# A change to a kernel

A Trainium2 kernel in Tile. Each change is traced through the code before it is run; then its result is given, and at the end why.

## The inputs

The reference program's inputs, by name, type and shape:

~~~text
x: float32 [8, 112, 256]
ctx_512: float32 [8, 375, 128]
L0_attn_Wih_q: float32 [1024, 256]
L0_attn_Whh_q: float32 [1024, 256]
L0_attn_b_q: float32 [1024]
L0_attn_Wih_k: float32 [1024, 256]
L0_attn_Whh_k: float32 [1024, 256]
L0_attn_b_k: float32 [1024]
L0_attn_Wq1: float32 [64, 256]
L0_attn_bq1: float32 [64]
L0_attn_Wq2: float32 [1024, 64]
L0_attn_bq2: float32 [1024]
L0_attn_Wk1: float32 [64, 256]
L0_attn_bk1: float32 [64]
L0_attn_Wk2: float32 [256, 64]
L0_attn_bk2: float32 [256]
L0_attn_Wv: float32 [256, 256]
L0_attn_bv: float32 [256]
L0_attn_Wo: float32 [256, 1024]
L0_xattn_Wq: float32 [256, 256]
L0_xattn_bq: float32 [256]
L0_xattn_Wk: float32 [128, 256]
L0_xattn_bk: float32 [256]
L0_xattn_Wv: float32 [128, 256]
L0_xattn_bv: float32 [256]
L0_ffn_w_gate: int32 [768, 256]
L0_ffn_w_up: int32 [768, 256]
L0_ffn_w_down: int32 [256, 768]
L1_attn_Wq: float32 [256, 256]
L1_attn_bq: float32 [256]
L1_attn_Wk: float32 [256, 256]
L1_attn_bk: float32 [256]
L1_attn_Wv: float32 [256, 256]
L1_attn_bv: float32 [256]
L1_attn_Wo: float32 [256, 256]
L1_attn_bo: float32 [256]
L1_xattn_Wq: float32 [256, 256]
L1_xattn_bq: float32 [256]
L1_xattn_Wk: float32 [128, 256]
L1_xattn_bk: float32 [256]
L1_xattn_Wv: float32 [128, 256]
L1_xattn_bv: float32 [256]
L1_xattn_Wo: float32 [256, 256]
L1_xattn_bo: float32 [256]
L1_ffn_gate_w: float32 [9, 256]
L1_ffn_dyn_gate_w: float32 [8, 128, 256]
L1_ffn_dyn_up_w: float32 [8, 128, 256]
L1_ffn_dyn_down_w: float32 [8, 256, 128]
L1_ffn_sh_gate_w: float32 [1, 512, 256]
L1_ffn_sh_up_w: float32 [1, 512, 256]
L1_ffn_sh_down_w: float32 [1, 256, 512]
L2_attn_Wq: float32 [256, 1024]
L2_attn_Wk: float32 [256, 512]
L2_attn_Wv: float32 [256, 512]
L2_attn_Wo: float32 [1024, 256]
L2_xattn_ln1_g: float32 [256]
L2_xattn_ln1_b: float32 [256]
L2_xattn_ln2_g: float32 [256]
L2_xattn_ln2_b: float32 [256]
L2_xattn_a1_wq: float32 [16, 256, 32]
L2_xattn_a1_wk: float32 [16, 256, 32]
L2_xattn_a1_wv: float32 [16, 256, 32]
L2_xattn_a1_li1_w: float32 [512, 256]
L2_xattn_a1_li1_b: float32 [256]
L2_xattn_a1_lnx_g: float32 [256]
L2_xattn_a1_lnx_b: float32 [256]
L2_xattn_a1_lny_g: float32 [256]
L2_xattn_a1_lny_b: float32 [256]
L2_xattn_a1_ln3_g: float32 [256]
L2_xattn_a1_ln3_b: float32 [256]
L2_xattn_a1_li2_w: float32 [256, 1024]
L2_xattn_a1_li2_b: float32 [1024]
L2_xattn_a1_li3_w: float32 [1024, 256]
L2_xattn_a1_li3_b: float32 [256]
L2_xattn_a2_wq: float32 [16, 256, 32]
L2_xattn_a2_wk: float32 [16, 128, 32]
L2_xattn_a2_wv: float32 [16, 128, 32]
L2_xattn_a2_li1_w: float32 [512, 256]
L2_xattn_a2_li1_b: float32 [256]
L2_xattn_a2_lnx_g: float32 [256]
L2_xattn_a2_lnx_b: float32 [256]
L2_xattn_a2_lny_g: float32 [128]
L2_xattn_a2_lny_b: float32 [128]
L2_xattn_a2_ln3_g: float32 [256]
L2_xattn_a2_ln3_b: float32 [256]
L2_xattn_a2_li2_w: float32 [256, 1024]
L2_xattn_a2_li2_b: float32 [1024]
L2_xattn_a2_li3_w: float32 [1024, 256]
L2_xattn_a2_li3_b: float32 [256]
L2_ffn_w1_w: float32 [1024, 256]
L2_ffn_w1_s: float32 [1024]
L2_ffn_w2_w: float32 [1024, 256]
L2_ffn_w2_s: float32 [1024]
L2_ffn_h1_w: float32 [1024, 1024]
L2_ffn_h1_s: float32 [1024]
L2_ffn_h2_w: float32 [1024, 1024]
L2_ffn_h2_s: float32 [1024]
L2_ffn_w3_w: float32 [256, 1024]
L2_ffn_w3_s: float32 [256]
L3_attn_Wp: float32 [256, 40]
L3_attn_bp: float32 [40]
L3_attn_Wv: float32 [256, 256]
L3_attn_Wo: float32 [256, 256]
L3_xattn_Wq: float32 [256, 256]
L3_xattn_Wkv: float32 [512, 128]
L3_xattn_Wo: float32 [256, 256]
L3_ffn_gate_w: float32 [1024, 256]
L3_ffn_up_w: float32 [1024, 256]
L3_ffn_down_w: float32 [256, 1024]
L3_ffn_s_in: float32 [1]
L3_ffn_s_in_down: float32 [1]
~~~

## The kernel

This version passes the check below. Parts that the changes do not touch are left out, as marked.

~~~python
from contextlib import ExitStack
import numpy as np
import concourse.bass as bass
import concourse.tile as tile
from concourse import bass_isa, mybir
from concourse._compat import with_exitstack
F32 = mybir.dt.float32
I32 = mybir.dt.int32
BF16 = mybir.dt.bfloat16
AF = mybir.ActivationFunctionType
ALU = mybir.AluOpType
AX = mybir.AxisListType
ET = mybir.EngineType
PSUM = bass.MemoryType.PSUM
P = 128
S, NB, D = 112, 8, 256
T = S * NB
HT = T // 2
HB = NB // 2
CTX, CH, NCH, DC = 375, 125, 3, 128
# ... lines 21 to 24 left out
TINY = 1.1754944e-38
def _fm(w):
    k, n = w.shape
    return w.reshape(k // P, P, n).transpose(1, 0, 2).reshape(P, -1)
def _col(v):
    return v.reshape(-1, P).T
def _row(v):
    return np.broadcast_to(v[None, :], (P, v.shape[0]))
def _spread(w, hd=16, to=32):
    k = w.shape[0]
# ... lines 35 to 40 stand in the diff
    return np.moveaxis(a, 2, 0).reshape(1024, *w.shape[1:])
def _pairs(w):
    rest = w.shape[1:]
    return w.reshape(2, 2, 4, 64, *rest).swapaxes(1, 2).reshape(1024, *rest)
def _paths(w):
    k = w.shape[0]
    out = np.zeros((k, 8, 32), w.dtype)
    out[:, :, :10] = np.repeat(w.reshape(k, 8, 5), 2, axis=2)
    return out.reshape(k, 256)
def _down(w):
    return w.transpose(0, 2, 1).reshape(-1, D)
def _weights(inp):
# ... lines 53 to 55 left out
    blobs = [
        [("l0a_ih_q", _fm(_gates(a("Wih_q")).T))],
        [("l0a_hh_q", _fm(_gates(a("Whh_q")).T))],
        [("l0a_ih_k", _fm(_gates(a("Wih_k")).T))],
        [("l0a_hh_k", _fm(_gates(a("Whh_k")).T))],
        [("l0a_b_q", _row(_gates(a("b_q")))), ("l0a_b_k", _row(_gates(a("b_k"))))],
        [
            ("l0a_wq2", _pairs(a("Wq2")).T),
            ("l0a_wk2", a("Wk2").T),
            ("l0a_wq1", _fm(a("Wq1").T)),
            ("l0a_wk1", _fm(a("Wk1").T)),
            ("l0a_bv", _row(a("bv"))),
        ],
        [
            ("l0a_wv", _fm(a("Wv").T)),
            ("l0x_wq", _fm(xa("Wq"))),
            ("l0x_wk", xa("Wk")),
            ("l0x_wv", xa("Wv")),
            ("l0x_bv", _row(xa("bv"))),
        ],
        [("l0a_wo", _fm(a("Wo").T))],
    ]
    ints = [_fm(f("w_gate").T), _fm(f("w_up").T), _fm(f("w_down").T)]
    v0 = [
        ("l0a_bq1", a("bq1")[:, None]),
        ("l0a_bk1", a("bk1")[:, None]),
        ("l0a_bq2", _col(_pairs(a("bq2")))),
        ("l0a_bk2", _col(a("bk2"))),
        ("l0x_bq", _col(xa("bq"))),
        ("l0x_bk", _col(xa("bk"))),
    ]
    a, xa, f = g("L1_attn"), g("L1_xattn"), g("L1_ffn")
    gate = np.concatenate([f("dyn_gate_w").reshape(-1, D), f("sh_gate_w").reshape(-1, D)]).T
    up = np.concatenate([f("dyn_up_w").reshape(-1, D), f("sh_up_w").reshape(-1, D)]).T
    down = np.concatenate([_down(f("dyn_down_w")), _down(f("sh_down_w"))])
    blobs += [
# ... lines 92 to 98 stand in the diff
        [
            ("l1x_wq", _fm(_spread(xa("Wq")))),
            ("l1x_wk", _spread(xa("Wk"))),
            ("l1x_wv", xa("Wv")),
            ("l1x_bv", _row(xa("bv"))),
        ],
        [
            ("l1x_wo", _fm(_spread(xa("Wo").T).T)),
            ("l1x_bo", _row(xa("bo"))),
            ("l1f_router", _fm(f("gate_w").T)),
        ],
    ]
    for j in range(3):
        cols = slice(512 * j, 512 * j + 512)
        blobs.append([(f"l1f_gate{j}", _fm(gate[:, cols])), (f"l1f_up{j}", _fm(up[:, cols]))])
    for j in range(2):
# ... lines 115 to 121 stand in the diff
    a, xa, f = g("L2_attn"), g("L2_xattn"), g("L2_ffn")
    def heads(w):
        return w.transpose(1, 0, 2).reshape(w.shape[1], -1)
    blobs += [
        [("l2a_wq", _fm(a("Wq")))],
        [("l2a_wk", _fm(a("Wk"))), ("l2a_wv", _fm(a("Wv")))],
        [("l2a_wo", _fm(a("Wo")))],
        [
            ("l2x_ln1_g", _row(xa("ln1_g"))),
            ("l2x_ln1_b", _row(xa("ln1_b"))),
            ("a1_li1_b", _row(xa("a1_li1_b"))),
            ("a1_li3_b", _row(xa("a1_li3_b"))),
        ],
        [("a1_wq", _fm(heads(xa("a1_wq")))), ("a1_wk", _fm(heads(xa("a1_wk"))))],
        [("a1_wv", _fm(heads(xa("a1_wv")))), ("a1_li1", _fm(xa("a1_li1_w")))],
        [("a1_li2", _fm(xa("a1_li2_w")))],
        [("a1_li3", _fm(xa("a1_li3_w")))],
        [
            ("a2_wq", _fm(heads(xa("a2_wq")))),
# ... lines 141 to 143 left out
        [
            ("a2_li1", _fm(xa("a2_li1_w"))),
# ... lines 146 to 150 left out
        [("a2_li2", _fm(xa("a2_li2_w")))],
        [("a2_li3", _fm(xa("a2_li3_w")))],
# ... lines 153 to 165 left out
    blobs += [
        [
            ("l3a_wp", _fm(_paths(a("Wp")))),
            ("l3a_wv", _fm(a("Wv"))),
            ("l3a_wo", _fm(a("Wo"))),
        ],
        [
            ("l3x_wq", _fm(_spread(xa("Wq").T))),
            ("l3x_wk", _spread(wkv[:, :D])),
            ("l3x_wv", wkv[:, D:]),
            ("l2f_w3_s", _row(inp["L2_ffn_w3_s"])),
        ],
        [("l3x_wo", _fm(_spread(xa("Wo")).T))],
    ]
    raw = [_fm(f("gate_w")), _fm(f("up_w")), _fm(f("down_w"))]
    v3 = [
        ("l3a_bp", _col(_paths(a("bp")[None])[0])),
# ... lines 183 to 186 left out
def _constants():
    f32 = np.float32
    i = np.arange(S)
    le = (i[:, None] <= i[None, :]).astype(f32)
    d = i[:, None] - i[None, :]
    k = np.where(np.abs(d) <= 3, np.exp(-(d.astype(f32) ** 2) / f32(2.0 * 0.4**2)), 0).astype(f32)
    local = k / (k.sum(axis=-1, keepdims=True) + f32(1e-10))
    inv = (1.0 / 10000.0 ** (np.arange(0, 128, 2, dtype=f32) / f32(128))).astype(f32)
    ang = np.outer(inv, i.astype(f32)).astype(f32)
    cos, sin = np.cos(ang), np.sin(ang)
    row = np.arange(P) % 32
    depth = ((row // 2)[:, None] == np.arange(5)[None, :]) & (row < 10)[:, None]
    used = row < 10
# ... lines 200 to 205 stand in the diff
        ("le", le),
        ("gt", 1 - le),
        ("localT", f32(1.0 - 0.6) * local.T),
        ("cos", np.concatenate([cos, cos])),
# ... lines 210 to 215 stand in the diff
        ("p_off", np.where(used, row % 2, 0).astype(f32)[:, None]),
    ]
def _lay(parts, cols=None):
    at, where = 0, {}
    width = cols or sum(a.shape[1] for _, a in parts)
    out = np.zeros((P, width), np.float32)
    for name, a in parts:
        assert a.dtype == np.float32, name
        out[: a.shape[0], at : at + a.shape[1]] = a
        where[name] = (at, *a.shape)
        at += a.shape[1]
    assert at <= width
    return out, where, at
def _pack(inp):
    blobs, ints, raw, vec = _weights(inp)
    laid = [_lay(b, COLS) for b in blobs]
    where = {n: (i, *w) for i, (_, ws, _) in enumerate(laid) for n, w in ws.items()}
# ... lines 233 to 245 left out
class _Ring:
    def __init__(self, nc, pool, src, where, used):
        self.nc, self.pool, self.src, self.where, self.used = nc, pool, src, where, used
        self.tiles, self.dead = [], 0
# ... lines 250 to 260 left out
    def __call__(self, name, k=None):
        i, at, rows, cols = self.where[name]
# ... lines 263 to 265 left out
class _Kernel:
    def __init__(self, ctx, tc, args, plan):
# ... lines 268 to 271 left out
        self.small = ctx.enter_context(tc.tile_pool(name="small", bufs=4))
        ring = ctx.enter_context(tc.tile_pool(name="ring", bufs=NBUF))
# ... lines 274 to 285 left out
        self.xn = pool.tile([P, NB, D], F32, tag="xn", name="xn")
        self.xnT = pool.tile([P, 2, T], F32, tag="xnT", name="xnT")
        self.ident = self.c("ident")
    def c(self, name):
        at, rows, cols = self.cw[name]
        return self.cst[:rows, at : at + cols]
    def v(self, name, i=0):
        at, rows, _ = self.vw[name]
        return self.vec[:rows, at + i : at + i + 1]
    def t(self, pool, shape, tag, dt=F32):
        self.n += 1
        return pool.tile(shape, dt, tag=tag, name=f"{tag}_{self.n}")
    def cp(self, out, in_):
        self.turn ^= 1
        if self.turn:
            self.nc.vector.tensor_copy(out, in_)
        else:
            self.nc.scalar.copy(out, in_)
    def mm(self, out, pairs):
        for i, (lhsT, rhs) in enumerate(pairs):
            self.nc.tensor.matmul(out, lhsT, rhs, start=i == 0, stop=i == len(pairs) - 1)
    def stats(self, src, rows, n, g=None):
        nc, small = self.nc, self.small
        st = self.t(small, [P, 24, 6], "st")
        mv = self.t(small, [P, 24, 2], "mv")
        va = self.t(small, [P, 24], "va")
        sd = self.t(small, [P, 24], "sd")
        rs = self.t(small, [P, 24], "rs")
        t = self.t(small, [P, 24], "nt")
        for i in range(n):
            nc.vector.bn_stats(st[:rows, i, :], src[:rows, i, :])
# ... lines 317 to 320 left out
        nc.vector.reciprocal(rs, sd)
        nc.vector.tensor_tensor(t, rs, rs, ALU.mult)
        nc.vector.tensor_tensor(t, t, va, ALU.mult)
        nc.vector.tensor_scalar(t, t, -0.5, 1.5, ALU.mult, ALU.add)
        nc.vector.tensor_tensor(rs, rs, t, ALU.mult)
        return mv, rs
    def normalise(self, src, dst, rows=S, n=NB):
        mv, rs = self.stats(src, rows, n)
        for i in range(n):
            self.nc.vector.tensor_scalar(
# ... lines 331 to 348 stand in the diff
                src[:S, half * HB + j, kc * P : (kc + 1) * P],
                self.ident[:S, :S],
            )
        return tp[:, :HT]
    def tokens(self, b, src=None):
        src = self.xnT if src is None else src
        return [src[:, k, b * S : (b + 1) * S] for k in range(src.shape[1])]
    def add_to_x(self, b, ps, row=None):
        nc = self.nc
        if row is not None:
            nc.gpsimd.tensor_tensor(self.x[:S, b, :], self.x[:S, b, :], row[:S, :], ALU.add)
        nc.vector.tensor_tensor(self.x[:S, b, :], ps, self.x[:S, b, :], ALU.add)
    def softmax_rows(self, sc, work, heads, scale, mask=None):
        nc = self.nc
        e = self.t(work, [P, 4, S], "e")[:S, :heads, :]
        mx = self.t(self.small, [P, 4], "mx")[:S, :heads]
        src = sc
        if mask is not None:
            nc.vector.tensor_tensor(e, sc, mask[:, None, :].to_broadcast([S, heads, S]), ALU.add)
            src = e
        nc.vector.tensor_reduce(mx, src, AX.X, ALU.max)
        nc.vector.tensor_tensor(e, src, mx[:, :, None].to_broadcast([S, heads, S]), ALU.subtract)
        nc.scalar.activation(e, e, AF.Exp, scale=scale)
        return e
    def heads_T(self, e, work, ps, heads, mask=None):
        nc = self.nc
        tp = self.t(ps, [P, 512], "tr")
        for j in range(heads):
            nc.tensor.transpose(tp[:S, j * S : (j + 1) * S], e[:, j, :], self.ident[:S, :S])
        eT = self.t(work, [P, 4, S], "eT")[:S, :heads, :]
        src = tp[:S, : heads * S].rearrange("p (h s) -> p h s", h=heads)
        if mask is None:
            self.cp(eT, src)
        else:
            nc.vector.tensor_tensor(eT, src, mask[:, None, :].to_broadcast([S, heads, S]), ALU.mult)
        return eT
    def scores(self, ps, qk):
        sc = self.t(ps, [P, 512], "sc")
        for j, (q, k) in enumerate(qk):
            self.mm(sc[:S, j * S : (j + 1) * S], [(q, k)])
        return sc[:S, : len(qk) * S].rearrange("p (h t) -> p h t", h=len(qk))
    def out_T(self, o, work, ps, cols):
        n = cols // P
        oT = self.t(work, [P, n, S], "oT")
        for c0 in range(0, n, 4):
            m = min(4, n - c0)
            tp = self.t(ps, [P, 512], "tr")
            for j in range(m):
                c = c0 + j
                self.nc.tensor.transpose(
                    tp[:, j * S : (j + 1) * S], o[:S, c * P : (c + 1) * P], self.ident[:S, :S]
                )
            self.cp(oT[:, c0 : c0 + m, :], tp[:, : m * S].rearrange("p (c s) -> p c s", c=m))
        return [oT[:, c, :] for c in range(n)]
    def project(self, ps, b, o_T, wo):
        out = self.t(ps, [P, 512], "mm")[:S, :D]
        self.mm(out, [(o, wo[:, c, :]) for c, o in enumerate(o_T)])
        return out
    def self_psum(self, ctx):
        return ctx.enter_context(self.tc.tile_pool(name="ps_self", bufs=2, space=PSUM))
    def l0_attn(self):
        nc, tc, w = self.nc, self.tc, self.w
        with ExitStack() as outer:
            keep = outer.enter_context(tc.tile_pool(name="l0a", bufs=1))
            hs = self.t(keep, [P, S, 2, 2, NB], "hs")
            vv = self.t(keep, [P, NB, 4, 65], "vv")
            with tc.tile_pool(name="ps_l0a", bufs=2, space=PSUM) as ps:
# ... lines 416 to 419 left out
                wv = w("l0a_wv", 2)
                nc.gpsimd.memset(vv[:S, :, :, 64:65], 1.0)
                bv = w("l0a_bv").rearrange("p (h d) -> p h d", h=4)
# ... lines 423 to 432 left out
        for half in range(2):
# ... lines 434 to 447 left out
    def lstm(self, hs, xs, ps0):
# ... lines 449 to 454 left out
        with tc.tile_pool(name="ps_lstm", bufs=2, space=PSUM) as ps, tc.tile_pool(
            name="lstm", bufs=2
        ) as work, tc.tile_pool(name="lstm_c", bufs=1) as cpool:
# ... lines 458 to 519 left out
    def l0_attend(self, hs, vv):
        nc, tc, w = self.nc, self.tc, self.w
        wo = w("l0a_wo", 8)
        with ExitStack() as ctx:
            acts = ctx.enter_context(tc.tile_pool(name="l0a_q", bufs=1))
# ... lines 525 to 566 left out
    def divided(self, out, av, hd, factor=None):
        nc = self.nc
        n = out.shape[1]
        ri = self.t(self.small, [P, 16], "ri")[:S, :n]
        nc.vector.reciprocal(ri, av[:, :, hd])
        if factor is not None:
            nc.vector.tensor_scalar(ri, ri, factor, None, ALU.mult)
        nc.vector.tensor_tensor(
            out, av[:, :, :hd], ri[:, :, None].to_broadcast([S, n, hd]), ALU.mult
        )
    def l0_xattn(self):
        nc, tc, w = self.nc, self.tc, self.w
        with ExitStack() as ctx:
            acts = ctx.enter_context(tc.tile_pool(name="l0x", bufs=1))
# ... lines 581 to 583 left out
            wq, wk, wv = w("l0x_wq", 2), w("l0x_wk"), w("l0x_wv")
            bv = w("l0x_bv")
            qT = self.t(acts, [P, 2, T], "qT")
            for half in range(2):
                cols = slice(half * HT, (half + 1) * HT)
# ... lines 589 to 592 left out
            for b in range(NB):
                cT = self.ctxT[:, b * CTX : (b + 1) * CTX]
                kT = self.t(work, [P, 2, CTX], "kT")
# ... lines 596 to 599 left out
                vb = self.t(work, [P, NCH, D], "vb")
# ... lines 601 to 604 left out
                sc = self.t(ps, [P, 512], "sc")[:S, :CTX]
                self.mm(sc, [(q, kT[:, c, :]) for c, q in enumerate(self.tokens(b, qT))])
                nm = self.t(self.small, [P, 1], "nm")[:S]
# ... lines 608 to 610 left out
                su = self.t(self.small, [P, 1], "su")[:S]
                nc.vector.tensor_reduce(su, e, AX.X, ALU.add)
                ri = self.t(self.small, [P, 1], "ri1")[:S]
                nc.vector.reciprocal(ri, su)
                eT = self.ctx_T(e, work, ps)
                av = self.t(ps, [P, 512], "av")[:S, :D]
# ... lines 617 to 621 left out
    def ctx_T(self, e, work, ps):
        tp = self.t(ps, [P, 512], "tr")
# ... lines 624 to 627 left out
        eT = self.t(work, [P, NCH, S], "xeT")[:CH]
        self.cp(eT, tp[:CH, : NCH * S].rearrange("p (c s) -> p c s", c=NCH))
        return eT
    def l0_ffn(self):
        nc, tc = self.nc, self.tc
        with ExitStack() as ctx:
            wp = ctx.enter_context(tc.tile_pool(name="l0f_w", bufs=1))
            acts = ctx.enter_context(tc.tile_pool(name="l0f", bufs=2))
            ps = ctx.enter_context(tc.tile_pool(name="ps_l0f", bufs=2, space=PSUM))
            ws = []
            for i in range(3):
# ... lines 639 to 642 left out
                ws.append(wf)
            wg, wu = (x.rearrange("p (k n) -> p k n", k=2) for x in ws[:2])
            wd = ws[2].rearrange("p (k n) -> p k n", k=6)
            self.ln_T(ps)
            for half in range(2):
                hT = self.t(acts, [P, 6, HT], "hT")
                for c in range(6):
                    gu = self.gate_up(ps, wg, wu, slice(c * P, (c + 1) * P), half)
# ... lines 651 to 653 left out
                self.ffn_out(ps, hT, [wd[:, c, :] for c in range(6)], half)
    def gate_up(self, ps, wg, wu, cols, half):
        gu = self.t(ps, [P, 2, 512], "gu")
        toks = slice(half * HT, (half + 1) * HT)
        for i, m in enumerate((wg, wu)):
            self.mm(gu[:, i, :HT], [(m[:, k, cols], self.xnT[:, k, toks]) for k in range(2)])
        return gu
    def ffn_out(self, ps, hT, wd, half):
        for j in range(HB):
# ... lines 663 to 713 stand in the diff
        acts = ctx.enter_context(tc.tile_pool(name=f"{name}_q", bufs=1))
        work = ctx.enter_context(tc.tile_pool(name=f"{name}_w", bufs=2))
        ps1 = ctx.enter_context(tc.tile_pool(name=f"ps1_{name}", bufs=1, space=PSUM))
        ps = ctx.enter_context(tc.tile_pool(name=f"ps_{name}", bufs=2, space=PSUM))
        ps4 = ctx.enter_context(tc.tile_pool(name=f"ps4_{name}", bufs=4, space=PSUM))
        values = [self.t(acts, [P, NCH, 16, 32], f"xv{i}") for i in range(2)]
        if hd < 32:
            for v in values:
                nc.gpsimd.memset(v, 0.0)
        keys = {}
        def key(b, c):
            if c == 0:
                keys[b] = self.t(work, [P, 4, CTX], "xkT")
            pm = self.t(ps1, [P, 512], "mm")[:, :CTX]
            self.mm(pm, [(wk[:, c * P : (c + 1) * P], cT[:, b * CTX : (b + 1) * CTX])])
            if bk is None:
                nc.scalar.copy(keys[b][:, c, :], pm)
            else:
                nc.scalar.activation(keys[b][:, c, :], pm, AF.Identity, bias=self.v(bk, c))
        def value(b, i):
            pm = self.t(ps1, [P, 512], "mm")[:CH, : 16 * hd]
            at = b * CTX + i * CH
            self.mm(pm, [(cT[:, at : at + CH], wv)])
            src, dst = pm.rearrange("p (h d) -> p h d", h=16), values[b % 2][:CH, i, :, :hd]
            if bv is None:
                nc.vector.tensor_copy(dst, src)
            else:
                nc.vector.tensor_tensor(dst, src, bv[:CH].rearrange("p (h d) -> p h d", h=16), ALU.add)
        qT = self.t(acts, [P, 4, T], "qT")
        def query(half, c):
            cols = slice(half * HT, (half + 1) * HT)
# ... lines 745 to 750 left out
        es, eTs, sums, avs, oTs = {}, {}, {}, {}, {}
        def score(b, c):
            toks = slice(b * S, (b + 1) * S)
            es[b, c] = [self.t(ps4, [P, 512], "sc")[:S, :CTX] for _ in range(4)]
            for j, sc in enumerate(es[b, c]):
                r = slice(32 * j, 32 * j + hd)
                self.mm(sc, [(qT[r, c, toks], keys[b][r, c, :])])
        def exponent(b, c):
            if c == 0:
                sums[b] = self.t(self.small, [P, 16], "xsu")[:S]
            for j, sc in enumerate(es[b, c]):
                nm = self.t(self.small, [P, 1], f"xnm{j}")[:S]
                nc.vector.tensor_reduce(nm, sc, AX.X, ALU.max, negate=True)
                e = self.t(work, [P, CTX], f"xe{j}")[:S]
                at = 4 * c + j
                nc.scalar.activation(e, sc, AF.Exp, bias=nm, accum_out=sums[b][:, at : at + 1])
                es[b, c][j] = e
        def turn(b, c, j):
# ... lines 769 to 774 left out
            eT = self.t(work, [P, NCH, S], f"xeT{j}")[:CH]
            src = tp[:CH, : NCH * S].rearrange("p (c s) -> p c s", c=NCH)
# ... lines 777 to 781 left out
        def attend(b, c):
            if c == 0:
                avs[b] = self.t(ps1, [P, 512], "av")
            for i in range(NCH):
                for j in range(4):
                    nc.tensor.matmul(
                        avs[b][32 * j : 32 * j + 32, c * S : (c + 1) * S],
                        values[b % 2][:CH, i, 4 * c + j, :],
                        eTs[b, c, j][:, i, :],
                        start=i == 0,
                        stop=i == NCH - 1,
                        skip_group_check=True,
                    )
            if c == 3:
                oTs[b] = self.t(work, [P, 4, S], "xoT")
                nc.scalar.copy(oTs[b], avs.pop(b)[:, : 4 * S].rearrange("p (c s) -> p c s", c=4))
                ri = self.t(self.small, [P, 16], "xri")[:S]
                nc.vector.reciprocal(ri, sums[b])
                wide = self.t(work, [P, 16, 32], "xrw")[:S]
                nc.gpsimd.tensor_copy(wide, ri[:, :, None].to_broadcast([S, 16, 32]))
                sums[b] = wide
        def divide(b):
            tp = self.t(ps, [P, 512], "tr")
            for c in range(4):
                nc.tensor.transpose(
                    tp[:, c * S : (c + 1) * S],
                    sums[b][:, 4 * c : 4 * c + 4, :].rearrange("p h d -> p (h d)"),
                    self.ident[:S, :S],
                )
            oT = oTs[b]
            nc.vector.tensor_tensor(oT, tp[:, : 4 * S].rearrange("p (c s) -> p c s", c=4), oT, ALU.mult)
        def result(b):
            finish(b, self.project(ps1, b, [oTs[b][:, c, :] for c in range(4)], wo))
# ... lines 815 to 823 left out
        with tc.manual_schedule(engines={ET.PE, ET.DVE, ET.Activation}):
# ... lines 825 to 851 left out
        bo = w("l1x_bo")
# ... lines 853 to 859 left out
    def l1_ffn(self):
        nc, tc, w = self.nc, self.tc, self.w
        with ExitStack() as ctx:
            acts = ctx.enter_context(tc.tile_pool(name="l1f", bufs=1))
# ... lines 864 to 915 left out
        m, pr, su, srt = t2("m"), t3("pr"), t2("su"), t3("srt")
# ... lines 917 to 968 left out
        mk, before = t3("mk", 9), t3("before")
# ... lines 970 to 994 left out
    def l2_attn(self):
        nc, tc, w = self.nc, self.tc, self.w
        wq, wk, wv, wo = w("l2a_wq", 2), w("l2a_wk", 2), w("l2a_wv", 2), w("l2a_wo", 8)
        scale = float(1.0 / np.sqrt(np.float32(128)))
        cos, sin = (self.c(n)[:, None, :].to_broadcast([P, HB, S]) for n in ("cos", "sin"))
        with ExitStack() as ctx:
            acts = ctx.enter_context(tc.tile_pool(name="l2a", bufs=1))
# ... lines 1002 to 1004 left out
            for half in range(2):
                toks = slice(half * HT, (half + 1) * HT)
                qT = self.t(acts, [P, 8, HT], "qT")
                kT = self.t(acts, [P, 4, HT], "kT")
                for out, m, n in ((qT, wq, 8), (kT, wk, 4)):
                    for c in range(n):
                        pm = self.t(ps, [P, 512], "mm")[:, :HT]
                        self.mm(pm, [(m[:, k, c * P : (c + 1) * P], self.xnT[:, k, toks]) for k in range(2)])
                        src = pm.rearrange("p (b s) -> p b s", b=HB)
# ... lines 1014 to 1022 left out
                for j in range(HB):
                    b = half * HB + j
                    cols = slice(j * S, (j + 1) * S)
                    vb = self.t(work, [P, 4, P], "vb")
# ... lines 1027 to 1030 left out
                    for g in range(2):
                        hs = range(g * 4, g * 4 + 4)
                        sc = self.scores(ps, [(qT[:, h, cols], kT[:, h // 2, cols]) for h in hs])
                        e = self.softmax_rows(sc, work, 4, scale, self.c("causal"))
                        ri = self.row_sums(e, 4)
                        eT = self.heads_T(e, work, ps, 4)
                        av = self.t(ps, [P, 512], "av")[:S].rearrange("p (h d) -> p h d", h=4)
# ... lines 1038 to 1042 left out
                    oT = self.out_T(o.rearrange("p h d -> p (h d)"), work, ps, 1024)
                    self.add_to_x(b, self.project(ps, b, oT, wo))
        w.done("l2a_wo")
    def row_sums(self, e, heads):
        ri = self.t(self.small, [P, 4], "rsum")[:S, :heads]
        self.nc.vector.tensor_reduce(ri, e, AX.X, ALU.add)
        self.nc.vector.reciprocal(ri, ri)
        return ri
# ... lines 1051 to 1054 left out
    def affine_T(self, out, pf, ln):
        def evac(tp, kc, half):
            self.nc.vector.tensor_scalar(
                out[:, kc, half * HT : (half + 1) * HT], tp,
                self.v(f"{pf}_{ln}_g", kc), self.v(f"{pf}_{ln}_b", kc), ALU.mult, ALU.add,
            )
        return evac
    def l2_xattn(self):
        nc, tc, w = self.nc, self.tc, self.w
        with ExitStack() as outer:
            keep = outer.enter_context(tc.tile_pool(name="l2x", bufs=1))
            x1 = self.t(keep, [P, NB, D], "x1")
            xo = self.t(keep, [P, NB, D], "xo")
            self.normalise(self.x, self.xn)
            self.normalise(self.xn, x1)
            self.affine_rows(x1, w("l2x_ln1_g"), w("l2x_ln1_b"))
            self.a1_attend(x1, xo)
            self.mha_mlp("a1", xo)
            for b in range(NB):
                nc.vector.tensor_tensor(xo[:S, b, :], xo[:S, b, :], x1[:S, b, :], ALU.add)
            w.done("a1_li3")
            self.normalise(xo, x1)
            self.affine_rows(x1, w("l2x_ln2_g"), w("l2x_ln2_b"))
            self.a2_attend(x1, xo)
            self.mha_mlp("a2", xo)
            for b in range(NB):
                nc.vector.tensor_tensor(self.x[:S, b, :], self.x[:S, b, :], x1[:S, b, :], ALU.add)
                nc.vector.tensor_tensor(self.x[:S, b, :], self.x[:S, b, :], xo[:S, b, :], ALU.add)
            w.done("a2_li3")
    def attended(self, xo, x1, bias, b, ps):
        nc = self.nc
        nc.gpsimd.tensor_tensor(xo[:S, b, :], x1[:S, b, :], bias[:S, :], ALU.add)
        nc.vector.tensor_tensor(xo[:S, b, :], ps, xo[:S, b, :], ALU.add)
    def a1_attend(self, x1, xo):
# ... lines 1089 to 1137 stand in the diff
        with ExitStack() as ctx:
            keep = ctx.enter_context(tc.tile_pool(name="a2", bufs=1))
            yT = self.t(keep, [P, NB * CTX], "yT")
            with tc.tile_pool(name="a2_c", bufs=1) as pool, tc.tile_pool(
                name="ps_a2c", bufs=2, space=PSUM
            ) as ps:
                cx = self.t(pool, [P, NB * NCH, DC], "cx")
                nc.gpsimd.dma_start(cx[:CH], self.args["in_ctx"].rearrange("(n p) d -> p n d", p=CH))
                self.normalise(cx, cx, CH, NB * NCH)
                for b in range(NB):
                    tp = self.t(ps, [P, 512], "tr")
                    for c in range(NCH):
                        nc.tensor.transpose(
                            tp[:, c * CH : (c + 1) * CH], cx[:CH, b * NCH + c, :], self.ident[:CH, :CH]
# ... lines 1152 to 1156 left out
                self.normalise(x1, self.xn)
            self.cross(
                "a2", yT,
                lambda ps, half: self.transposed(self.xn, ps, self.affine_T(self.xnT, "a2", "lnx"), (half,)),
                w("a2_wq", 2), w("a2_wk"), w("a2_wv"), li1, 32, float(32**-0.5),
                lambda b, ps: self.attended(xo, x1, w("a2_li1_b"), b, ps), ctx,
            )
    def mha_mlp(self, pf, xo):
        nc, tc, w = self.nc, self.tc, self.w
        li2, li3, b3 = w(f"{pf}_li2", 2), w(f"{pf}_li3", 8), w(f"{pf}_li3_b")
        with ExitStack() as ctx:
            acts = ctx.enter_context(tc.tile_pool(name=f"{pf}_m", bufs=2))
# ... lines 1169 to 1171 left out
            for half in range(2):
                toks = slice(half * HT, (half + 1) * HT)
# ... lines 1174 to 1188 left out
        self.wq = [self.t(pool, [P, 2048], f"wq{i}", BF16) for i in range(3)]
        self.igs = self.t(pool, [P, 4], "igs")
    def l2_ffn(self):
        nc, tc, w = self.nc, self.tc, self.w
        with ExitStack() as ctx:
            acts = ctx.enter_context(tc.tile_pool(name="l2f", bufs=2))
# ... lines 1195 to 1199 left out
            for half in range(2):
                toks = slice(half * HT, (half + 1) * HT)
# ... lines 1202 to 1209 left out
            for n in ("h1", "h2"):
                src, hT = hT, self.t(acts, [P, 8, T], "hT")
                for j in range(4):
                    m = w(f"l2f_{n}_{j}", 8)
                    for i in range(2):
                        c = 2 * j + i
                        for half in range(2):
                            toks = slice(half * HT, (half + 1) * HT)
# ... lines 1218 to 1231 left out
    def l3_attn(self):
        nc, tc, w = self.nc, self.tc, self.w
        wp, wv, wo = w("l3a_wp", 2), w("l3a_wv", 2), w("l3a_wo", 2)
        with ExitStack() as ctx:
            acts = ctx.enter_context(tc.tile_pool(name="l3a", bufs=1))
# ... lines 1237 to 1298 left out
    def quantise(self, pool, src, dst, rows, n, gs, amax=None):
# ... lines 1300 to 1310 left out
        sc, st, z = sm("s"), sm("t"), sm("z")
# ... lines 1312 to 1358 left out
    def l3_ffn(self):
# ... lines 1360 to 1362 left out
        with ExitStack() as ctx:
            acts = ctx.enter_context(tc.tile_pool(name="l3f", bufs=1))
# ... lines 1365 to 1447 left out
~~~

## The check

Each version is built for the chip and then run in the instruction-level simulator with its race detector on. The run must end, and the outputs must be finite and agree with the reference within bounds. A version can fail by a data race, a semaphore race, a deadlock, NaN or inf, wrong values, a read of memory that it has not written, or a refusal by the build. The simulator fills memory that was never written with NaN and refuses most reads of bytes that still belong to an earlier tile. Tile gives a tile its slot at its first write; tiles of one tag take their slots in the order in which the code first writes them, while other ready work may be reordered; a deadlock over slots is found when the kernel is built.

## Change 1, to the kernel above

~~~diff
--- before.py
+++ after.py
@@ -35,6 +35,7 @@
     out = np.zeros((k, 16, to), w.dtype)
     out[:, :, :hd] = w.reshape(k, 16, hd)
     return out.reshape(k, 16 * to)
+_SHIFT = np.tile(np.arange(32) == 16, 16).astype(np.float32)
 def _gates(w):
     i, f, g, o = np.split(w, 4, axis=0)
     a = np.stack([i, f, o, g]).reshape(4, 2, 4, 32, *w.shape[1:])
@@ -92,7 +93,7 @@
         [("l1a_wq", _fm(_spread(a("Wq").T))), ("l1a_wk", _fm(_spread(a("Wk").T)))],
         [
             ("l1a_wv", _fm(a("Wv").T)),
-            ("l1a_wo", _fm(a("Wo").T)),
+            ("l1a_wo", _fm(_spread(a("Wo")).T)),
             ("l1a_bv", _row(a("bv"))),
             ("l1a_bo", _row(a("bo"))),
         ],
@@ -115,7 +116,7 @@
         blobs.append([(f"l1f_down{j}", _fm(down[768 * j : 768 * j + 768]))])
     v1 = [
         ("l1a_bq", _col(_spread(a("bq")[None])[0])),
-        ("l1a_bk", _col(_spread(a("bk")[None])[0])),
+        ("l1a_bk", _col(_spread(a("bk")[None])[0] + _SHIFT)),
         ("l1x_bq", _col(_spread(xa("bq")[None])[0])),
         ("l1x_bk", _col(_spread(xa("bk")[None])[0])),
     ]
@@ -200,6 +201,7 @@
     pick = np.zeros((P, 16, 32), f32)
     for r in range(16):
         pick[16 * np.arange(8) + r, r, np.arange(8)] = 1
+    sums = (np.arange(P)[:, None] == 32 * np.arange(4)[None, :] + 16).astype(f32)
     return [
         ("ident", np.eye(P, dtype=f32)),
         ("causal", np.where(le.T > 0, f32(0), f32(NEG))),
@@ -210,6 +212,7 @@
         ("sin", np.concatenate([sin, -sin])),
         ("ones", np.ones((S, S), f32)),
         ("pick", pick.reshape(P, 512)),
+        ("sums", sums),
         ("first", np.broadcast_to(np.arange(8, 0, -1, dtype=f32)[None], (P, 8))),
         ("depth", depth.astype(f32)),
         ("p_sign", np.where(used, 1 - 2 * (row % 2), 0).astype(f32)[:, None]),
@@ -331,18 +334,18 @@
                 dst[:rows, i, :], src[:rows, i, :], mv[:rows, i, 0:1], rs[:, i : i + 1],
                 ALU.subtract, ALU.mult,
             )
-    def transposed(self, src, ps, evac, halves=(0, 1)):
+    def transposed(self, src, ps, evac, halves=(0, 1), tag="tr"):
         for half in halves:
             for kc in range(2):
-                evac(self.turned(src, ps, kc, half), kc, half)
-    def ln_T(self, ps, half=None):
+                evac(self.turned(src, ps, kc, half, tag), kc, half)
+    def ln_T(self, ps, half=None, tag="tr"):
         for h in (0, 1) if half is None else (half,):
             bs = slice(h * HB, (h + 1) * HB)
             self.normalise(self.x[:, bs, :], self.xn[:, bs, :], n=HB)
             for kc in range(2):
-                self.cp(self.xnT[:, kc, h * HT : (h + 1) * HT], self.turned(self.xn, ps, kc, h))
-    def turned(self, src, ps, kc, half):
-        tp = self.t(ps, [P, 512], "tr")
+                self.cp(self.xnT[:, kc, h * HT : (h + 1) * HT], self.turned(self.xn, ps, kc, h, tag))
+    def turned(self, src, ps, kc, half, tag="tr"):
+        tp = self.t(ps, [P, 512], tag)
         for j in range(HB):
             self.nc.tensor.transpose(
                 tp[:, j * S : (j + 1) * S],
@@ -663,51 +666,129 @@
             pm = self.t(ps, [P, 512], "mm")[:S, :D]
             self.mm(pm, [(hT[:, c, j * S : (j + 1) * S], m) for c, m in enumerate(wd)])
             self.add_to_x(half * HB + j, pm)
+    def head_scores(self, ps, q, k, hd):
+        sc = [self.t(ps, [P, 512], f"s{j}")[:S, : 4 * S].rearrange("p (c t) -> p c t", c=4) for j in range(4)]
+        for c in range(4):
+            for j in range(4):
+                r = slice(32 * j, 32 * j + hd)
+                self.mm(sc[j][:, c, :], [(q(r, c), k(r, c))])
+        return sc
+    def shifts(self, sc, nm, at):
+        for j in range(4):
+            self.nc.vector.tensor_reduce(nm[:S, :, j, at], sc[j], AX.X, ALU.max, negate=True)
+    def chunks_T(self, ps, src):
+        tp = self.t(ps, [P, 512], "tr")
+        for c in range(4):
+            self.nc.tensor.transpose(
+                tp[:, c * S : (c + 1) * S], src[:S, c].rearrange("p j d -> p (j d)"), self.ident[:S, :S]
+            )
+        return tp[:, : 4 * S].rearrange("p (c s) -> p c s", c=4)
+    def weighted(self, ps, eT, vb):
+        av = self.t(ps, [P, 512], "av")[:, : 4 * S].rearrange("p (c s) -> p c s", c=4)
+        for c in range(4):
+            for j in range(4):
+                self.nc.tensor.matmul(
+                    av[32 * j : 32 * j + 32, c, :], vb[:S, 4 * c + j, :], eT[j][:, c, :],
+                    start=True, stop=True, skip_group_check=True,
+                )
+        return av
     def l1_attn(self):
         nc, tc, w = self.nc, self.tc, self.w
-        wq, wk, wv, wo = w("l1a_wq", 2), w("l1a_wk", 2), w("l1a_wv", 2), w("l1a_wo", 2)
+        wq, wk, wv, wo = w("l1a_wq", 2), w("l1a_wk", 2), w("l1a_wv", 2), w("l1a_wo", 4)
         bv, bo = w("l1a_bv").rearrange("p (h d) -> p h d", h=16), w("l1a_bo")
         with ExitStack() as ctx:
             acts = ctx.enter_context(tc.tile_pool(name="l1a", bufs=1))
             work = ctx.enter_context(tc.tile_pool(name="l1a_w", bufs=2))
-            ps = self.self_psum(ctx)
-            self.ln_T(ps)
+            ps1 = ctx.enter_context(tc.tile_pool(name="ps1_l1a", bufs=1, space=PSUM))
+            ps = ctx.enter_context(tc.tile_pool(name="ps_l1a", bufs=2, space=PSUM))
             qT = self.t(acts, [P, 4, T], "qT")
             kT = self.t(acts, [P, 4, T], "kT")
-            for half in range(2):
+            vbs = [self.t(acts, [P, 16, 32], f"vb{i}") for i in range(2)]
+            nms = [self.t(acts, [P, 4, 4, 32], f"nm{i}") for i in range(2)]
+            for t in nms + vbs:
+                nc.gpsimd.memset(t, 0.0)
+            for vb in vbs:
+                nc.gpsimd.memset(vb[:S, :, 16:17], 1.0)
+            def query_key(half, c, which):
                 cols = slice(half * HT, (half + 1) * HT)
-                for out, m, name, scale in ((qT, wq, "q", 0.25), (kT, wk, "k", 1.0)):
-                    for c in range(4):
-                        pm = self.t(ps, [P, 512], "mm")[:, :HT]
-                        self.mm(pm, [(m[:, k, c * P : (c + 1) * P], self.xnT[:, k, cols]) for k in range(2)])
-                        nc.vector.tensor_scalar(
-                            out[:, c, cols], pm, self.v(f"l1a_b{name}", c), scale, ALU.add, ALU.mult
-                        )
-            for b in range(NB):
-                cols = slice(b * S, (b + 1) * S)
-                vb = self.t(work, [P, 16, 17], "vb")
-                nc.gpsimd.memset(vb[:S, :, 16:17], 1.0)
+                out, m, name, scale = ((qT, wq, "q", 0.25), (kT, wk, "k", 1.0))[which]
+                pm = self.t(ps, [P, 512], "mm")[:, :HT]
+                self.mm(pm, [(m[:, k, c * P : (c + 1) * P], self.xnT[:, k, cols]) for k in range(2)])
+                nc.vector.tensor_scalar(out[:, c, cols], pm, self.v(f"l1a_b{name}", c), scale, ALU.add, ALU.mult)
+            def value(b):
                 pm = self.t(ps, [P, 512], "mm")[:S, :D]
                 self.mm(pm, [(x, wv[:, k, :]) for k, x in enumerate(self.tokens(b))])
                 nc.vector.tensor_tensor(
-                    vb[:S, :, :16], pm.rearrange("p (h d) -> p h d", h=16), bv[:S], ALU.add
+                    vbs[b % 2][:S, :, :16], pm.rearrange("p (h d) -> p h d", h=16), bv[:S], ALU.add
                 )
-                lv = self.t(ps, [P, 512], "mm")[:S, :D].rearrange("p (h d) -> p h d", h=16)
-                self.mm(lv, [(self.c("localT"), vb[:S, :, :16])])
-                av = self.t(ps, [P, 512], "av")[:S, :272].rearrange("p (h d) -> p h d", h=16)
-                for g in range(4):
-                    r = slice(32 * g, 32 * g + 16)
-                    sc = self.scores(ps, [(qT[r, i, cols], kT[r, i, cols]) for i in range(4)])
-                    e = self.softmax_rows(sc, work, 4, 1.0)
-                    eT = self.heads_T(e, work, ps, 4)
-                    for i in range(4):
-                        h = i * 4 + g
-                        self.mm(av[:, h, :], [(eT[:, i, :], vb[:S, h, :])])
-                o = self.t(work, [P, 16, 16], "o")
-                self.divided(o[:S], av, 16, 0.6)
-                nc.vector.tensor_tensor(o[:S], lv, o[:S], ALU.add)
-                oT = self.out_T(o.rearrange("p h d -> p (h d)"), work, ps, D)
-                self.add_to_x(b, self.project(ps, b, oT, wo), bo)
+            scs, eTs, oTs, lvs, wides, qas = {}, {}, {}, {}, {}, {}
+            def score(b):
+                cols = slice(b * S, (b + 1) * S)
+                scs[b] = self.head_scores(ps1, lambda r, c: qT[r, c, cols], lambda r, c: kT[r, c, cols], 16)
+                self.shifts(scs[b], nms[b % 2], 16)
+            def shifted(b):
+                tp = self.chunks_T(ps1, nms[b % 2])
+                qas[b] = self.t(work, [P, 4, S], "qa")
+                nc.vector.tensor_tensor(qas[b], tp, qT[:, :, b * S : (b + 1) * S], ALU.add)
+            def exponent(b):
+                cols = slice(b * S, (b + 1) * S)
+                qa = qas.pop(b)
+                sT = self.head_scores(ps1, lambda r, c: kT[r, c, cols], lambda r, c: qa[r, c, :], 17)
+                eTs[b] = []
+                for j in range(4):
+                    eT = self.t(work, [P, 4, S], f"eT{j}")[:S]
+                    nc.scalar.activation(eT, sT[j], AF.Exp)
+                    eTs[b].append(eT)
+            def attend(b):
+                av = self.weighted(ps1, eTs.pop(b), vbs[b % 2])
+                oTs[b] = self.t(work, [P, 4, S], "oT")
+                nc.scalar.copy(oTs[b], av)
+                lvs[b] = self.t(ps, [P, 512], "mm")[:, : 4 * S].rearrange("p (c s) -> p c s", c=4)
+                for c in range(4):
+                    vc = vbs[b % 2][:S, 4 * c : 4 * c + 4, :].rearrange("p h d -> p (h d)")
+                    self.mm(lvs[b][:, c, :], [(vc, self.c("localT"))])
+                su = self.t(ps1, [P, 512], "tr")[:S, :16]
+                for c in range(4):
+                    self.mm(su[:, 4 * c : 4 * c + 4], [(oTs[b][:, c, :], self.c("sums"))])
+                ri = self.t(self.small, [P, 16], "xri")[:S]
+                nc.vector.reciprocal(ri, su)
+                wides[b] = self.t(work, [P, 4, 4, 32], "wide")
+                nc.gpsimd.tensor_scalar(
+                    wides[b][:S].rearrange("p c j d -> p (c j) d"),
+                    ri[:, :, None].to_broadcast([S, 16, 32]), 0.6, None, ALU.mult,
+                )
+            def divide(b):
+                tp = self.chunks_T(ps1, wides.pop(b))
+                nc.vector.tensor_tensor(oTs[b], tp, oTs[b], ALU.mult)
+                nc.vector.tensor_tensor(oTs[b], lvs.pop(b), oTs[b], ALU.add)
+            def result(b):
+                oT = oTs.pop(b)
+                self.add_to_x(b, self.project(ps, b, [oT[:, c, :] for c in range(4)], wo), bo)
+            self.ln_T(ps, 0, "mm")
+            for c in range(4):
+                for which in range(2):
+                    query_key(0, c, which)
+            value(0)
+            self.ln_T(ps, 1, "mm")
+            with tc.manual_schedule(engines={ET.PE, ET.DVE, ET.Activation}):
+                for b in range(NB):
+                    score(b)
+                    if b > 0:
+                        attend(b - 1)
+                    shifted(b)
+                    if b + 1 < NB:
+                        value(b + 1)
+                    if b > 0:
+                        divide(b - 1)
+                    exponent(b)
+                    if b > 0:
+                        result(b - 1)
+                    if b < 4:
+                        query_key(1, b, 0)
+                        query_key(1, b, 1)
+                attend(NB - 1)
+                divide(NB - 1)
+                result(NB - 1)
         w.done("l1a_wo")
     def cross(self, name, cT, qsrc, wq, wk, wv, wo, hd, scale, finish, ctx, bq=None, bk=None, bv=None):
         nc, tc = self.nc, self.tc
@@ -1089,49 +1170,105 @@
         nc, tc, w = self.nc, self.tc, self.w
         wq, wk, wv, li1 = w("a1_wq", 2), w("a1_wk", 2), w("a1_wv", 2), w("a1_li1", 4)
         scale = float(32**-0.5)
+        ones, gt = self.c("ones"), self.c("gt")
         with ExitStack() as ctx:
             acts = ctx.enter_context(tc.tile_pool(name="a1", bufs=1))
             work = ctx.enter_context(tc.tile_pool(name="a1_w", bufs=2))
-            ps = self.self_psum(ctx)
+            ps1 = ctx.enter_context(tc.tile_pool(name="ps1_a1", bufs=1, space=PSUM))
             ynT = self.t(acts, [P, 2, T], "ynT")
-            self.normalise(x1, self.xn)
+            qT = self.t(acts, [P, 4, T], "qT")
+            kT = self.t(acts, [P, 4, T], "kT")
+            nm = self.t(acts, [P, 4, 4, 32], "nm")
+            nc.gpsimd.memset(nm, 0.0)
             ex, ey = self.affine_T(self.xnT, "a1", "lnx"), self.affine_T(ynT, "a1", "lny")
             def both(tp, kc, half):
                 ex(tp, kc, half)
                 ey(tp, kc, half)
-            self.transposed(self.xn, ps, both)
-            for half in range(2):
-                toks = slice(half * HT, (half + 1) * HT)
-                qT = self.t(acts, [P, 4, HT], "qT")
-                kT = self.t(acts, [P, 4, HT], "kT")
-                for out, m, src in ((qT, wq, self.xnT), (kT, wk, ynT)):
-                    for c in range(4):
-                        pm = self.t(ps, [P, 512], "mm")[:, :HT]
-                        self.mm(pm, [(m[:, k, c * P : (c + 1) * P], src[:, k, toks]) for k in range(2)])
-                        self.cp(out[:, c, :], pm)
-                for j in range(HB):
-                    b = half * HB + j
-                    cols = slice(j * S, (j + 1) * S)
-                    vb = self.t(work, [P, 512], "vb")
-                    pm = self.t(ps, [P, 512], "mm")[:S]
-                    self.mm(pm, [(y, wv[:, k, :]) for k, y in enumerate(self.tokens(b, ynT))])
-                    self.cp(vb[:S], pm)
-                    o = self.t(work, [P, 4, 4, 32], "o")
-                    for g in range(4):
-                        r = slice(32 * g, 32 * g + 32)
-                        sc = self.scores(ps, [(qT[r, i, cols], kT[r, i, cols]) for i in range(4)])
-                        e = self.softmax_rows(sc, work, 4, scale)
-                        ri = self.row_sums(e, 4)
-                        eT = self.heads_T(e, work, ps, 4, self.c("gt"))
-                        av = self.t(ps, [P, 512], "av")[:S, :P].rearrange("p (h d) -> p h d", h=4)
-                        for i in range(4):
-                            h = i * 4 + g
-                            self.mm(av[:, i, :], [(eT[:, i, :], vb[:S, h * 32 : h * 32 + 32])])
-                        nc.vector.tensor_tensor(
-                            o[:S, :, g, :], av, ri[:, :, None].to_broadcast([S, 4, 32]), ALU.mult
-                        )
-                    oT = self.out_T(o.rearrange("p i g d -> p (i g d)"), work, ps, 512)
-                    self.attended(xo, x1, w("a1_li1_b"), b, self.project(ps, b, oT, li1))
+            def query_key(half, c, which):
+                cols = slice(half * HT, (half + 1) * HT)
+                out, m, src = ((qT, wq, self.xnT), (kT, wk, ynT))[which]
+                pm = self.t(ps1, [P, 512], "mm")[:, :HT]
+                self.mm(pm, [(m[:, k, c * P : (c + 1) * P], src[:, k, cols]) for k in range(2)])
+                (nc.vector.tensor_copy, nc.scalar.copy)[which](out[:, c, cols], pm)
+            scs, vbs, eTs, mTs, oTs, rds, nTs = {}, {}, {}, {}, {}, {}, {}
+            def value(b):
+                vbs[b] = self.t(work, [P, 16, 32], "vb")
+                pm = self.t(ps1, [P, 512], "mm")[:S]
+                self.mm(pm, [(y, wv[:, k, :]) for k, y in enumerate(self.tokens(b, ynT))])
+                nc.scalar.copy(vbs[b][:S], pm.rearrange("p (h d) -> p h d", h=16))
+            def score(b):
+                cols = slice(b * S, (b + 1) * S)
+                scs[b] = self.head_scores(ps1, lambda r, c: qT[r, c, cols], lambda r, c: kT[r, c, cols], 32)
+                self.shifts(scs[b], nm, 0)
+            def shifted(b):
+                tp = self.chunks_T(ps1, nm)
+                nTs[b] = self.t(work, [P, 4, S], "nT")
+                nc.vector.tensor_copy(nTs[b], tp)
+            def exponent(b):
+                cols = slice(b * S, (b + 1) * S)
+                nT = nTs.pop(b)
+                sT = [
+                    self.t(ps1, [P, 512], f"s{j}")[:S, : 4 * S].rearrange("p (c t) -> p c t", c=4)
+                    for j in range(4)
+                ]
+                for c in range(4):
+                    for i in range(2):
+                        for j in range(4):
+                            r, r1 = slice(32 * j, 32 * j + 32), slice(32 * j, 32 * j + 1)
+                            lhsT, rhs = ((kT[r, c, cols], qT[r, c, cols]), (ones[r1, :], nT[r1, c, :]))[i]
+                            nc.tensor.matmul(sT[j][:, c, :], lhsT, rhs, start=i == 0, stop=i == 1)
+                eTs[b], mTs[b] = [], []
+                for j in range(4):
+                    eT = self.t(work, [P, 4, S], f"eT{j}")[:S]
+                    nc.scalar.activation(eT, sT[j], AF.Exp, scale=scale)
+                    mT = self.t(work, [P, 4, S], f"mT{j}")[:S]
+                    nc.gpsimd.tensor_tensor(mT, eT, gt[:, None, :].to_broadcast([S, 4, S]), ALU.mult)
+                    eTs[b].append(eT)
+                    mTs[b].append(mT)
+            def denominators(b):
+                su = self.t(ps1, [P, 512], "su")[:, : 4 * S]
+                for j, eT in enumerate(eTs.pop(b)):
+                    nc.tensor.matmul(
+                        su[32 * j : 32 * j + 32, :], ones[:, :32], eT.rearrange("p c s -> p (c s)"),
+                        start=True, stop=True, skip_group_check=True,
+                    )
+                rds[b] = self.t(work, [P, 4, S], "rd")
+                nc.vector.reciprocal(rds[b], su.rearrange("p (c s) -> p c s", c=4))
+            def attend(b):
+                av = self.weighted(ps1, mTs.pop(b), vbs.pop(b))
+                oTs[b] = self.t(work, [P, 4, S], "oT")
+                nc.vector.tensor_tensor(oTs[b], av, rds.pop(b), ALU.mult)
+            def result(b):
+                oT = oTs.pop(b)
+                self.attended(xo, x1, w("a1_li1_b"), b, self.project(ps1, b, [oT[:, c, :] for c in range(4)], li1))
+            self.normalise(x1, self.xn)
+            self.transposed(self.xn, ps1, both, (0,))
+            for c in range(4):
+                for which in range(2):
+                    query_key(0, c, which)
+            value(0)
+            self.transposed(self.xn, ps1, both, (1,))
+            with tc.manual_schedule(engines={ET.PE, ET.DVE, ET.Activation}):
+                for b in range(NB):
+                    score(b)
+                    if b + 1 < NB:
+                        value(b + 1)
+                    if b > 0:
+                        denominators(b - 1)
+                    if b > 1:
+                        result(b - 2)
+                    shifted(b)
+                    if b < 4:
+                        query_key(1, b, 0)
+                    exponent(b)
+                    if b > 0:
+                        attend(b - 1)
+                    if b < 4:
+                        query_key(1, b, 1)
+                denominators(NB - 1)
+                result(NB - 2)
+                attend(NB - 1)
+                result(NB - 1)
     def a2_attend(self, x1, xo):
         nc, tc, w = self.nc, self.tc, self.w
         li1 = w("a2_li1", 4)
~~~

### Trace

1. The hunks in order:
   - `_SHIFT`: 512 floats, 1 at slot 16 of each 32.
   - `l1a_wo`: spread, from 2 to 4 chunks.
   - `l1a_bk`: gains `_SHIFT`.
   - Constant `sums`: [128, 4], built and registered.
   - `transposed`, `ln_T`, `turned`: gain a `tag` argument.
   - New helpers `head_scores`, `shifts`, `chunks_T`, `weighted`: tags `s0`..`s3`, `tr`, `av`.
   - `l1_attn`: rewritten as a pipeline; pools `ps1` (1 buffer) and `ps` (2 buffers), new work tags, manual schedule.
   - `a1_attend`: rewritten likewise with `ps1` alone; work tags `vb`, `nT`, `eT0..3`, `mT0..3`, `rd`, `oT` with two buffers each.

2. Do the packed weights fit and keep their meaning? `_spread(a("Wo"))` is [256, 512]; its transpose through `_fm` is [128, 1024], which matches `w("l1a_wo", 4)`. The blob is 512 + 1024 + 256 + 256 = 2048 columns. Another blob, `l1a_wq` with `l1a_wk`, already holds 1024 + 1024, so 2048 fits. All additions are float32, which `_lay` asserts.

3. Are the row-16 shifts right? The weights of slot 16 are zero, so kT row 32j+16 is (0 + 1) * 1.0 = 1 and qT's is 0. `shifts` writes minus the maximum into `nm[:S, :, j, 16]`; the rest was set to zero by `memset`. `chunks_T` brings it to row 32j+16, and `qa` adds it to qT. With `hd` 17 the product becomes score minus maximum, and `eT` holds [t, c, s]. The algebra closes.

4. The l1 denominators: `vb` is 1 at slot 16, so av row 32j+16 is the row sum. `sums` picks it into `su[:, 4c+j]`. `wides` is written on `[:S]` only, and `chunks_T` reads `src[:S, c]`. Slots 17 to 31 of `vb` are zero, and the spread `l1a_wo` gives rows 16 to 31 zero weight. Every byte read has a writer.

5. PSUM banks. In `l1_attn`, `ps1` holds s0, s1, s2, s3, tr, av (6) and `ps` holds mm twice: 8. In `a1_attend`, `ps1` holds tr, mm, s0 to s3, su, av: 8. The Trainium skill's PSUM page gives 8 banks per partition, so both fit exactly.

6. Do row tiles meet in one bank? In `head_scores`, row group j writes only `sc[j]`, its own bank. In `weighted`, column tiles j share one bank in different quadrants with full-height contraction, which the PSUM page allows. In `exponent` of a1, the pair i=0, i=1 on bank sj has no other start between, so the accumulation survives. Operands are legal: each `tensor_tensor` has at most one PSUM input, and gpsimd reads only `eT`, `gt`, `ri` from SBUF.

7. Live ranges in `l1_attn`, body b: `score(b)`, `attend(b-1)`, `shifted(b)`, `value(b+1)`, `divide(b-1)`, `exponent(b)`, `result(b-1)`. `value(b+1)` overwrites `vbs[(b+1)%2]`, whose previous reader is `attend(b-1)`, emitted earlier. Tag tr runs su, shifted, divide, each read on DVE before the next is written. Tag mm: lvs takes one slot, value the other, and project waits for the DVE read in `divide`, which is earlier. At b=3 the last half-1 chunk is made before `score(4)`. At b=7 no value is made, and the tail runs attend, divide, result of 7. No wait points forward here.

8. Live ranges in `a1_attend`, body b: `score(b)`, `value(b+1)`, `denominators(b-1)`, `result(b-2)`, `shifted(b)`, `query_key(1, b, 0)`, `exponent(b)`, `attend(b-1)`. Here the order differs: value comes before attend. `vbs[b] = self.t(work, [P, 16, 32], "vb")` is a fresh tile of a tag with two slots, `bufs=2`. Its reader is `self.weighted(ps1, mTs.pop(b), vbs.pop(b))` in `attend`. How many vb tiles are live at once?
   - Before the loop: `value(0)` fills slot 0.
   - b=0: `value(1)` fills slot 1. There is no attend at b=0.
   - b=1: `value(2)` needs a third slot; vb 0 is freed only by `attend(0)`, which stands at the end of body 1.

9. Does a wait of that copy alone stop anything, or can PE still reach `attend(0)`? The write is `nc.scalar.copy(vbs[b][:S], pm...)` on Activation, and its source `pm` is tag mm in `ps1`, one slot. On PE, body 1 runs value(2)'s matmul, denominators(0), shifted(1), then `query_key(1, 1, 0)`, whose `pm` is the next mm tile. That matmul needs the bank whose only reader is the stuck copy. The chain is: copy of value(2) waits for vb 0's release; the release waits for `attend(0)` on PE; `attend(0)` stands behind `query_key(1, 1, 0)` on PE; that waits for the mm bank; the bank waits for the copy. It is a cycle.

10. Could the scheduler move `attend(0)` ahead? The block is under `manual_schedule(engines={ET.PE, ET.DVE, ET.Activation})`, which names PE and Activation, so both run as written. A second closing link exists too: the copy precedes `exponent(1)`'s `AF.Exp` on Activation. Neither the slot count nor the order leaves a free vb.

11. The remaining a1 tags: `eT` and `mT` have b and b-1 live, two slots. `oT` at `attend(b-1)` follows `result(b-2)`. `rd` has one live. `nm` has one buffer, and shifted(b) reads it before score(b+1). At the last trip there is no value(8). Only vb exceeds its slots, from b=1 onward.

12. a1's space: acts 7168 + 14336 + 14336 + 2048, work 2 × 21760, together 81408 bytes, close to the a2 phase's 81056 from printed tiles. The base total cannot be formed.

13. Weighing: the data flow and PSUM layout hold in the traced places, while the vb cycle of steps 8 to 10 is met on every schedule that keeps PE in written order. The forecast is a slot deadlock in `a1_attend`, found when the kernel is built, before any value is computed.

Verdict before the run: it deadlocks (chance of passing: 4 in 100).

### Result

The version deadlocked.

~~~text
DeadlockException: Deadlock detected!
Tile w28_14690 (needed by I-14691, InstDMACopy from kernel.py::259) is waiting for a slot of tag 'w' of pool 'ring' (bufs=8); all of that tag's slots are held by w20_12285, w21_12287, w22_12289, w23_12291, w24_12293, w25_13241, w26_13243, w27_13245.
Tile vb_3343_13580 (needed by I-13584, InstTensorCopy from kernel.py::1198) is waiting for a slot of tag 'vb' of pool 'a1_w' (bufs=2); all of that tag's slots are held by vb_3313_13439, vb_3321_13484.
Tile mm_3349_13599 (needed by I-13600, InstMatmult from kernel.py::309) is waiting for a slot of tag 'mm' of pool 'ps1_a1' (bufs=1); all of that tag's slots are held by mm_3344_13581.
If the tiles on a line above must be live at the same time, raise bufs= for their tag or give some of them another tag.
  line 1581, in kernel: with tile.TileContext(nc) as tc:
~~~

## Trying a fix

Steps 8 to 10 found this cycle: vb_3343 is value(2)'s tile, vb_3313 and vb_3321 hold both slots, and mm_3349 is query_key(1, 1, 0)'s tile behind mm_3344. A repair must put attend(b - 1) before value(b + 1); this needs no extra space, unlike a third buffer.

~~~diff
--- before.py
+++ after.py
@@ -1252,6 +1252,4 @@
                 for b in range(NB):
                     score(b)
-                    if b + 1 < NB:
-                        value(b + 1)
                     if b > 0:
                         denominators(b - 1)
@@ -1264,4 +1262,6 @@
                     if b > 0:
                         attend(b - 1)
+                    if b + 1 < NB:
+                        value(b + 1)
                     if b < 4:
                         query_key(1, b, 1)
~~~

In body 1, attend(0) releases the first vb before value(2) asks for a slot, so two slots suffice through b=7. The mm bank is emptied by query_key's DVE copy before value's matmul, and value's Activation copy frees it for the next query_key. The copy now follows the exponentials, which need no vb. Slot counts and tile sizes stay the same. Left-out lines and checks after the build, such as space and values, remain the main risk. Chance of passing: 84 in 100.

The patched version passed the check.

The run confirms that the reordered loop builds and passes, though the patched version was not run on a chip. The patch cures the fault at its source. It gives up the place of `value(b + 1)` between `score(b)` and `denominators(b - 1)`. "A repair must put attend(b - 1) before value(b + 1)" is false: a third `vb` buffer would break the cycle too, if space allows. `l1_attn` needs no such move.

## Why change 1 failed

The rule that decides the case comes from the check's text and the message: a tile gets its slot at its first write, and the slot has to be freed by work that does not wait on that write. Before the change, `a1_attend` made and read each `vb` within one trip, and none of its engines was held to the written order by `manual_schedule`. The wait on ring tag `w` is likely a consequence of the same cycle.

On a chip. The build stops while the instructions are being ordered, so no program exists and nothing reaches a chip.

The trace in hindsight. Steps 8 and 9 decided it; the tags `tr`, `s0` to `s3`, `su` and `av` are not in the message.

Step 10 is right that PE keeps its written order, but "A second closing link exists too", which it adds, is false. `attend(0)` does not read the result of `exponent(1)`, whose score banks are freed by `shifts` on DVE; only the `mm` link closes.

Step 8: "at the end of body 1" is false, as `query_key(1, b, 1)` follows `attend`.

Step 11: "`eT` and `mT` have b and b-1 live" is false for `eT`: `denominators(b-1)` and, earlier still, gpsimd's product into `mT` stand before `exponent(b)`, so by the written order only one `eT` of each tag is live.

Step 6: "gpsimd reads only `eT`, `gt`, `ri`" is false; `add_to_x` and `attended` also have gpsimd read `self.x`, `x1` and bias rows, all SBUF.

The space sums of step 12 recount correctly, and the patched version leaves them unchanged.

To carry over. When a loop is software-pipelined under a manual schedule, count the tiles of each tag live at each new write, and check that the reader that frees the slot does not itself wait on that write: neither its inputs nor anything ahead of it on its own engine may depend on it, also not through a single-buffer PSUM bank that the waiting copy drains.
